# A change to a kernel

A Trainium2 kernel in raw Bass. Each change is traced through the code before it is run; then its result is given, and at the end why.

## The inputs

From the reference program:

~~~python
kernel_name = 'mk_hybrid_d2_jaxref_r8_c460b9'
~~~

The reference program's inputs, by name, type and shape:

~~~text
L0_attn_a_x: float32 [1, 2048, 256]
L0_attn_a_Wq: float32 [256, 256]
L0_attn_a_Wk: float32 [256, 256]
L0_attn_a_Wv: float32 [256, 256]
L0_attn_a_Wo: float32 [256, 256]
L0_attn_b_Wq: float32 [256, 256]
L0_attn_b_Wk: float32 [256, 256]
L0_attn_b_Wv: float32 [256, 256]
L0_attn_b_Wo: float32 [256, 256]
L0_ffn_w_gate: float32 [1024, 256]
L0_ffn_w_up: float32 [1024, 256]
L0_ffn_w_down: float32 [256, 1024]
L1_attn_a_W_attn: float32 [256, 768]
L1_attn_a_W_proj: float32 [256, 256]
L1_attn_a_lambda_q1: float32 [256]
L1_attn_a_lambda_k1: float32 [256]
L1_attn_a_lambda_q2: float32 [256]
L1_attn_a_lambda_k2: float32 [256]
L1_attn_b_Wkv: float32 [256, 64]
L1_attn_b_Wkup: float32 [64, 256]
L1_attn_b_Wvup: float32 [64, 256]
L1_attn_b_Wq: float32 [256, 256]
L1_attn_b_Wqr: float32 [256, 64]
L1_attn_b_Wkr: float32 [64, 64]
L1_attn_b_Wo: float32 [256, 256]
L1_ffn_weight: float32 [256, 256]
L1_ffn_scale: float32 [256]
~~~

## The kernel

This version passes the check below. Parts that the changes do not touch are left out, as marked.

~~~python
from contextlib import ExitStack
import numpy as np
import concourse.bass as bass
from concourse import mybir
F32 = mybir.dt.float32
BF16 = mybir.dt.bfloat16
I32 = mybir.dt.int32
ALU = mybir.AluOpType
ACT = mybir.ActivationFunctionType
AX = mybir.AxisListType
P = 128
T, D, HID = 2048, 256, 1024
H, DH = 16, 16
NB = T // P
CH = 512
NC = T // CH
BPC = CH // P
KD = D // P
HG = 4
NG = H // HG
W1 = 1024
PARTS = 3
SROWS = 6 * DH
MROW = SROWS
KROWS = SROWS + PARTS
ROPE = 64
LATENT = 64
LN_EPS = 1e-5
EPS = 1e-7
LOWEST = -3.0e38
LAMBDA_INIT = 0.2
DIFF_SCALE = (D // H // 2) ** -0.5
MAX_NORM = 0.99
LAG = 2
SETS = 3
RING2 = 3
class Count:
    def __init__(self, base=0):
        self.base, self.k = base, 0
    def next(self):
        self.k += 1
        return self.base + self.k
class Layer:
    def __init__(self, name, causal, zeros, rope, sem):
        self.name, self.causal, self.zeros, self.rope = name, causal, zeros, rope
        self.units = []
        self.chunk_last = []
        for c in range(NC):
            for sb in range(BPC * (c + 1) if causal else NB):
                self.units.append(("s", c, sb, max(0, sb - BPC * c) * P if causal else 0))
            if zeros:
                self.units += [("e", c, None, 0), ("m", c, None, 0)]
            self.chunk_last.append(len(self.units) - 1)
        self.jobs = []
        for tb in range(NB):
            end = (tb + 1) * P if causal else T
            for i, s0 in enumerate(range(0, end, W1)):
                w = min(W1, end - s0)
                self.jobs += [(j, tb, i, s0, w, causal and s0 + w == end) for j in range(HG)]
        self.tiles = [(tb, i, s0, w) for j, tb, i, s0, w, _ in self.jobs if j == 0] if rope else []
        full = [u for u, x in enumerate(self.units) if x[0] == "s" and x[3] == 0 and x[2] < BPC * x[1]]
        self.added = {full[len(full) * (2 * n + 1) // (2 * KEPT)]: n for n in range(KEPT)} if rope else {}
        self.exps = [u for u, x in enumerate(self.units) if x[0] != "m"]
        self.exp_no = {u: HG * n for n, u in enumerate(self.exps)}
        self.n_exp = HG * len(self.exps)
        self.masked = [u for u, x in enumerate(self.units) if x[0] == "m" or (x[0] == "s" and self.diagonal(u))]
        self.mask_no = {u: HG * n for n, u in enumerate(self.masked)}
        self.n_mask = HG * len(self.masked)
        self.n_unit = len(self.units)
        self.chunk_first = [0] + [u + 1 for u in self.chunk_last[:-1]]
        self.plan()
        ring = lambda steps: sum(s[0] in ("mtr", "otr") or (s[0] == "max" and s[2] == 0) for s in steps)
        self.r_first, self.r_stage = ring(self.first), ring(self.stage)
        assert self.r_first % 2 == 0 and self.r_stage % 2 == 0
        n_first = sum(s[0] == "neg" for s in self.first)
        self.chain_first = n_first * CHAIN_NEG
        self.chain_stage = NC * (CHAIN_NEG + CHAIN_OUT)
        s = lambda x: sem(f"{name}_{x}")
        self.stack_in = s("stack_in")
        self.max_rows_in = s("max_rows_in")
        self.rope_in = s("rope_in")
        self.slot_ready = s("slot_ready")
        self.slot_free = s("slot_free")
        self.neg_ready = s("neg_ready")
        self.score_ready = s("score_ready")
        self.rope_added = s("rope_added")
        self.exp_done = s("exp_done")
        self.mask_done = s("mask_done")
        self.pv_done = s("pv_done")
        self.out_saved = s("out_saved")
        self.v_ready = s("v_ready")
        self.suffix_ready = s("suffix_ready")
        self.chain = s("chain")
    def diagonal(self, u):
        kind, c, sb, off = self.units[u]
        return self.causal and kind == "s" and sb >= BPC * c
    def plan(self):
        width = lambda u: (CH - self.units[u][3]) / CH
        ones, chunk_end = [], {}
        for n, (j, tb, i, s0, w, diag) in enumerate(self.jobs):
            for x in range(0, w, CH):
                ones.append((min(CH, w - x) / CH + (0.2 if x + CH >= w else 0), ("max", n, x // CH)))
            if n + 1 == len(self.jobs) or self.jobs[n + 1][1] // BPC > tb // BPC:
                c = tb // BPC
                ones += [(0.5, ("neg", c)), (2.0, ("mtr", c))]
                chunk_end[c] = sum(x[0] for x in ones)
        total = sum(x[0] for x in ones)
        twos = []
        for u in range(self.n_unit + LAG):
            if u < self.n_unit and self.units[u][0] != "m":
                r = 4 if self.rope else 1
                if u in self.added:
                    r = 0.2
                twos += [(r * width(u), ("score", u, j)) for j in range(HG)]
            if u >= LAG:
                k = u - LAG
                at = len(twos) - 2 if twos[-1][1][:2] == ("score", u) else len(twos)
                twos.insert(at, (4.3 * width(k) if self.units[k][0] == "s" else 6.0, ("pv", k)))
        whole = sum(x[0] for x in twos)
        start, run = {}, 0.0
        for cost, step in twos:
            if step[0] == "score" and step[1] in self.chunk_first and step[2] == 0:
                start[self.chunk_first.index(step[1])] = run / whole
            run += cost
        lead = max(chunk_end[c] - start[c] * total for c in range(NC)) + MARGIN * total
        n_lead, run = 0, 0.0
        while run < lead:
            run += ones[n_lead][0]
            n_lead += 1
        slots = lambda k: sum(s[0] == "mtr" or (s[0] == "max" and s[2] == 0) for _, s in ones[:k])
        while slots(n_lead) % 2 or (ones[n_lead][1][0] == "max" and ones[n_lead][1][2] > 0) or ones[n_lead][1][0] == "mtr":
            n_lead += 1
        self.first = [s + (0,) for _, s in ones[:n_lead]]
        def merge(ahead):
            steps, late, run, given, at = [], [], 0.0, 0.0, 0
            for cost, step in twos:
                while at < len(ahead) and (given < (run + cost / 2) / whole * total or late):
                    if late and not (ahead[at][1][0] == "max" and ahead[at][1][2] > 0):
                        break
                    given += ahead[at][0]
                    steps.append(ahead[at][1])
                    at += 1
                if late and late[0][0] <= run:
                    steps.append(late.pop(0)[1])
                steps.append(step)
                run += cost
                if step[0] == "pv" and step[1] in self.chunk_last:
                    c = self.chunk_last.index(step[1])
                    steps.append(("save", c))
                    late.append((run + 6.0, ("otr", c)))
            steps += [s for _, s in ahead[at:]]
            return steps + [s for _, s in late]
        rest = [(x, s + (0,)) for x, s in ones[n_lead:]]
        self.stage = merge(rest + [(x, s + (1,)) for x, s in ones[:n_lead]])
        self.last = merge(rest)
KEPT = 16
AR_RING = 3
AR_OUT = 4
MARGIN = 0.04
CHAIN_NEG = 4
CHAIN_OUT = 1
def build(nc, a, out):
    nc.disable_value_cache = True
    ctx = ExitStack()
    with ctx:
        def sb(name, shape, dt=F32):
            return ctx.enter_context(nc.sbuf_tensor(name, shape, dt))
        def sem(name):
            return ctx.enter_context(nc.semaphore(name))
        X = sb("X", [P, NB, D])
        HT = sb("HT", [P, NC, KD, CH])
        ON = HT[:].rearrange("p c k t -> p (c k t)").rearrange("p (b d) -> p b d", d=D)
        VALL = sb("VALL", [P, NB, D])
        VG = sb("VG", [P, NB, HG, 2 * DH])
        QF = sb("QF", [P, 2 * HG * T // 2])
        KF = sb("KF", [P, 2 * HG * T // 2])
        QS = QF[:].bitcast(BF16)
        KS = KF[:].bitcast(BF16)
        PF = sb("PF", [P, SETS * HG * CH])
        PT = PF[:].rearrange("p (u j t) -> p u j t", u=SETS, j=HG)
        WA = sb("WA", [P, 6144])
        WB = sb("WB", [P, 4096])
        WC = sb("WC", [P, 3072])
        MASKS = sb("MASKS", [P, 2, W1], BF16)
        JUNK = sb("JUNK", [P, W1], BF16)
        OS = sb("OS", [P, CH])
        IDF = sb("IDF", [P, P])
        IDB = sb("IDB", [P, P], BF16)
        ONE = sb("ONE", [P, 1])
        ONESEL = sb("ONESEL", [P, P], BF16)
        MP = sb("MP", [P, 2, NC, HG, BPC])
        MX = sb("MX", [P, 2, HG, BPC])
        NM = sb("NM", [P, HG, PARTS, BPC], BF16)
        MR = sb("MR", [P, P], BF16)
        RZ = sb("RZ", [P, BPC, HG])
        ST = sb("ST", [P, BPC, 6])
        MV = sb("MV", [P, BPC, 2])
        NW = sb("NW", [P, 8, BPC])
        LAM = sb("LAM", [P, 8])
        QSC = sb("QSC", [P, 1])
        SEL = sb("SEL", [P, 2])
        PS = ctx.enter_context(nc.psum_tensor("PS", [P, 8 * CH], F32))
        bank = lambda b, n=CH, o=0: PS[:, b * CH + o:b * CH + o + n]
        GT = QF[:, 0:4096].rearrange("p (m t) -> p m t", t=CH)
        LNH = QF[:, 4096:6144].rearrange("p (x b d) -> p x b d", x=2, d=D)
        OT = QF[:, 6144:8192].rearrange("p (x k t) -> p x k t", x=2, k=KD)
        TH = PF[:, 0:1024].rearrange("p (x t) -> p x t", x=2)
        TA = PF[:, 1024:2048].rearrange("p (x t) -> p x t", x=2)
        Y2 = PF[:, 2048:3072].rearrange("p (b d) -> p b d", d=D)
        CUM = PF[:, 2048:4096].rearrange("p (x k t) -> p x k t", x=2, k=KD)
        CKV = PF[0:LATENT, 3072:4096].rearrange("p (x t) -> p x t", x=2)
        VH = PF[:, 4096:5120].rearrange("p (k t) -> p k t", k=KD)
        VS = PF[:, 5120:6144].rearrange("p (x t) -> p x t", x=2)
        STG = PF[:, 4096:5632].bitcast(BF16).rearrange("p (x i t) -> p x i t", x=2, i=PARTS)
        COS = KF[0:ROPE, 4096:4096 + T]
        SIN = KF[0:ROPE, 4096 + T:4096 + 2 * T]
        RA = WA[0:ROPE, 5120:6144].rearrange("p (x t) -> p x t", x=2)
        WGT = WA[:, 0:2048].rearrange("p (k m) -> p k m", k=KD)
        WUT = WA[:, 2048:4096].rearrange("p (k m) -> p k m", k=KD)
        WDT = WA[:, 4096:6144].rearrange("p (m d) -> p m d", d=D)
        sq = lambda w, o: w[:, o:o + KD * D].rearrange("p (k n) -> p k n", k=KD)
        W0 = {x: sq(WB, 512 * i) for i, x in enumerate(("q", "k", "v", "o"))}
        WL = {x: sq(WB, 2048 + 512 * i) for i, x in enumerate(("q", "k", "v", "o"))}
        WAT = WB[:, 0:1536].rearrange("p (k n) -> p k n", k=KD)
        W1A = {"q": sq(WB, 1536), "k": sq(WB, 2048), "v": WAT[:, :, 2 * D:3 * D], "o": sq(WB, 2560)}
        FG = WC[:, 0:2048].rearrange("p (b j d) -> p b j d", b=NB, j=HG)
        W2 = {"q": sq(WC, 0), "o": sq(WC, 512)}
        WN = sq(WC, 1024)
        SCALE = WC[:, 1536:1792]
        WKV = WC[:, 1792:1920].rearrange("p (k n) -> p k n", k=KD)
        WQR = [WC[:, 1920 + 128 * i:2048 + 128 * i].rearrange("p (k n) -> p k n", k=KD) for i in range(2)]
        WKR = [WC[0:LATENT, 2176 + 64 * i:2240 + 64 * i] for i in range(2)]
        WKUP = WC[0:LATENT, 2304:2560]
        WVUP = WC[0:LATENT, 2560:2816]
        RS = WA[:, 0:5120].bitcast(BF16).rearrange("p (i t) -> p i t", t=T)
        AR = [WA[:, 5120:6144], WC[:, 1792:2816], MASKS[:].rearrange("p i s -> p (i s)").bitcast(F32)]
        XT = X[:].rearrange("p b d -> p (b d)")
        ARK = [w[:, n * CH:(n + 1) * CH] for w in (WB, XT) for n in range(KEPT // 2)]
        ARS = PF[:, 0:AR_OUT * W1].rearrange("p (n s) -> p n s", n=AR_OUT)
        ROPE_Q, ROPE_K = (0, 1, 2), (3, 3, 4)
        NAT = {"gate": QF[:, 0:2048].rearrange("p (m d) -> p m d", d=D),
               "up": QF[:, 2048:4096].rearrange("p (m d) -> p m d", d=D),
               "down": QF[:, 6144:8192].rearrange("p (r m) -> p r m", r=KD)}
        NATL = {x: PF[:, 2048 + 512 * i:2048 + 512 * (i + 1)].rearrange("p (e d) -> p e d", e=KD) for i, x in enumerate(("q", "k", "v", "o"))}
        LV = WC[:, 2048:3072].rearrange("p (i d) -> p i d", d=D)
        L0 = Layer("a", True, True, False, sem)
        L1 = Layer("b", False, False, False, sem)
        L2 = Layer("c", True, False, True, sem)
        scr = {(L.name, w): nc.dram_tensor(f"parts_{L.name}_{w}", (PARTS, D, T), BF16, kind="Internal").ap()
               for L in (L0, L1, L2) for w in "qk"}
        scr_x = nc.dram_tensor("residual", (P, NB, D), F32, kind="Internal").ap()
        scr_ar = nc.dram_tensor("rope_scores", (NB, P, T), F32, kind="Internal").ap()
        scr_r = {w: nc.dram_tensor(f"rope_parts_{w}", (PARTS, ROPE, T), BF16, kind="Internal").ap() for w in "qk"}
        x_in = sem("x_in")
        x_ins = [x_in] + [sem(f"x_in{c}") for c in range(1, NC)]
        w_nat_in = sem("w_nat_in")
        w0_in = sem("w0_in")
        w1_in = sem("w1_in")
        w2_in = sem("w2_in")
        lam_in = sem("lam_in")
        rope_tab_in = sem("rope_tab_in")
        const_ready = sem("const_ready")
        gp = sem("gp")
        d_ready, d_free = sem("d_ready"), sem("d_free")
        a_ready, a_free = sem("a_ready"), sem("a_free")
        tanh_ready = sem("tanh_ready")
        v_used = sem("v_used")
        norm_ready = sem("norm_ready")
        split_ready = sem("split_ready")
        middle_ready = sem("middle_ready")
        parts_ready = sem("parts_ready")
        parts_out = [sem("parts_out0"), sem("parts_out1")]
        n2_ready, n2_tanh = sem("n2_ready"), sem("n2_tanh")
        lam_dots, lam_exp, lam_done = sem("lam_dots"), sem("lam_exp"), sem("lam_done")
        perm_done = sem("perm_done")
        l1w_free = sem("l1w_free")
        out_dma = sem("out_dma")
        vc = sem("vc")
        x_done = sem("x_done")
        x_out, x_back = sem("x_out"), sem("x_back")
        ar_out = [sem(f"ar_out{i}") for i in range(AR_OUT)]
        ar_in = [sem(f"ar_in{i}") for i in range(AR_RING)]
        att = {"A": L0, "B": L1, "C": L2}
        def each(*kinds):
            return [(k, c) for k in kinds for c in range(NC)]
        def wave(*kinds):
            return [(kinds[i], c) for t in range(2 * len(kinds) + NC) for i in range(len(kinds)) for c in [t - 2 * i] if 0 <= c < NC]
        start = wave("in", "p0")
        start.insert(start.index(("p0", 0)) + 1, ("wt", 0))
        PROGRAM = [("in", start), ("A", None), ("", wave("o0", "ffn", "lin", "ffn") + each("p1")), ("B", None),
                   ("", wave("o1", "hyp", "p2") + each("ar")), ("C", None), ("", wave("o2", "hypout"))]
        HAS_NORM = {"in", "o0", "ffn", "lin", "o1", "hyp", "o2"}
        OUTW = {"o0": W0["o"], "o1": W1A["o"], "o2": W2["o"], "lin": WL["o"]}
        PROJ = {"p0": (L0, W0, T ** -0.5), "p1": (L1, W1A, None), "p2": (L2, W2, (DH + ROPE) ** -0.5)}
        N_TRANSPOSED = 16
        BANKS = {"in": (0, 0), "wt": (0, N_TRANSPOSED), "p0": (4, 2), "p1": (4, 2), "p2": (8, 3), "o0": (2, 2), "o1": (2, 2), "o2": (2, 2),
                 "ffn": (18, 0), "lin": (6, 2), "hyp": (2, 0), "hypout": (2, 0)}
        ar_banks = lambda c: (BPC * (c + 1), sum(L2.units[u][1] == c for u in L2.added))
        D_COUNT, A_COUNT, HT_AT = {}, {}, []
        NORM_OF = {}
        d_total, a_total = 0, 0
        for kind, steps in PROGRAM:
            if steps is None:
                D_COUNT[kind], A_COUNT[kind] = d_total, a_total
                continue
            pending = False
            for i, (k, c) in enumerate(steps):
                steps[i] = (k, c, d_total, a_total)
                d_banks, a_banks = ar_banks(c) if k == "ar" else BANKS[k]
                d_total += d_banks
                a_total += a_banks
                if k == "wt":
                    wt_done = a_total
                if pending:
                    a_total += KD
                    HT_AT.append(a_total)
                pending = k in HAS_NORM
                if pending:
                    NORM_OF[k, c] = len(HT_AT)
        L_KEY = {"a": "A", "b": "B", "c": "C"}
        block = ctx.enter_context(nc.Block())
        STACK_DMAS = 16 * 12
        ROW_DMAS = 16 * HG
        PARTS_ORDER = [("q", 0), ("q", 1), ("k", 0), ("k", 1)]
        N_CONST = 8
        passed = {n: sem(f"passed_{n}") for n in ("sp", "pool", "dve")}
        def settled(name, engine):
            engine.sem_inc(passed[name], 1)
        @block.sync
        def _(sp):
            xv = a["x"].rearrange("o (b p) d -> p (o b) d", p=P)
            for c in range(NC):
                sp.dma_start(X[:, BPC * c:BPC * (c + 1), :], xv[:, BPC * c:BPC * (c + 1), :]).then_inc(x_ins[c], 16)
            km = lambda w: w.rearrange("(k p) n -> p k n", p=P)
            for x in ("q", "k", "v", "o"):
                sp.dma_start(W0[x], km(a["L0a_" + x])).then_inc(w0_in, 16)
            sp.dma_start(NAT["gate"], km(a["gate"])).then_inc(w_nat_in, 16)
            sp.dma_start(NAT["up"], km(a["up"])).then_inc(w_nat_in, 16)
            sp.dma_start(NAT["down"], km(a["down"])).then_inc(w_nat_in, 16)
            for x in ("q", "k", "v", "o"):
                sp.dma_start(NATL[x], km(a["L0b_" + x])).then_inc(w_nat_in, 16)
            for i, x in enumerate(("lq1", "lk1", "lq2", "lk2")):
                sp.dma_start(LV[:, i, :], a[x].partition_broadcast(P)).then_inc(lam_in, 16)
            sp.dma_start(SEL[:], a["rows"]).then_inc(lam_in, 16)
            parts = Count()
            parts_at = {}
            def parts_to_dram(dst, rows):
                n = parts.next() - 1
                sp.wait_ge(parts_ready, n + 1)
                sp.dma_start(dst, STG[0:rows, n % 2, :, :]).then_inc(parts_out[n % 2], 16)
            def project(kind, c):
                L = PROJ[kind][0]
                t = slice(c * CH, (c + 1) * CH)
                for w, e in PARTS_ORDER:
                    parts_to_dram(scr[L.name, w][:, e * P:(e + 1) * P, t].rearrange("i f t -> f i t"), P)
                if L.rope:
                    for w in "qk":
                        parts_to_dram(scr_r[w][:, :, t].rearrange("i f t -> f i t"), ROPE)
                parts_at[L.name, c] = parts.k
# ... lines 360 to 363 left out
            def load_stacks(L, group, parity, t=slice(0, T)):
                def rows(w, i):
                    x = scr[L.name, w][i, bass.ds(group * (HG * DH), HG * DH), t]
                    return x.rearrange("(j d) t -> d j t", d=DH)
                for dst, w, order in ((QS, "q", (0, 0, 0, 1, 1, 2)), (KS, "k", (0, 1, 2, 0, 1, 0))):
                    for n, i in enumerate(order):
                        x = dst[n * DH:(n + 1) * DH, bass.ds(parity * (HG * T), HG * T)]
                        sp.dma_start(x.rearrange("d (j t) -> d j t", j=HG)[:, :, t], rows(w, i)).then_inc(L.stack_in, 16)
            def load_chunk(L, c):
                for i in range(2):
                    sp.wait_ge(parts_out[i], 16 * ((parts_at[L.name, c] + 1 - i) // 2))
                if c > 0:
                    sp.wait_ge(L.stack_in, c * STACK_DMAS)
                load_stacks(L, 0, 0, slice(c * CH, (c + 1) * CH))
            def max_rows(L, parity, c, ring):
                sp.wait_ge(L.slot_free, ring)
                settled("sp", sp)
                n = PARTS * BPC
                for j in range(HG):
                    dst = QS[MROW:KROWS, bass.ds(parity * (HG * T) + (j * T + c * CH), CH)]
                    sp.dma_start(dst.rearrange("i (n t) -> i n t", t=P), MR[j * n:(j + 1) * n, :]).then_inc(L.max_rows_in, 16)
            def ar_load(L, n):
                tb, i, s0, w = L.tiles[n]
                sp.dma_start(AR[n % AR_RING][:, 0:w], scr_ar[tb, :, s0:s0 + w]).then_inc(ar_in[n % AR_RING], 16)
            def rows_of(L, steps, group, base, more=True):
                ring = 0
                for step in steps:
                    if step[0] in ("mtr", "otr") or (step[0] == "max" and step[2] == 0):
                        ring += 1
                    if step[0] == "mtr":
                        max_rows(L, (group + step[2]) & 1, step[1], base + ring)
                    if L.rope and step[0] == "max" and L.jobs[step[1]][0] == HG - 1 and (step[2] + 1) * CH >= L.jobs[step[1]][4]:
                        n = step[1] // HG + AR_RING
                        if more or n < len(L.tiles):
                            sp.wait_ge(L.slot_free, base + ring)
                            settled("sp", sp)
                            ar_load(L, n % len(L.tiles))
            def rope_tiles(L, c, d0):
                if c == 0:
                    load_chunk(L, NC - 1)
                    rq, rk = scr_r["q"], scr_r["k"]
                    for i, (top, bottom) in enumerate(((rq[0], rq[0]), (rq[1], rq[1]), (rq[0], rq[2]), (rk[0], rk[1]), (rk[2], rk[0]))):
                        sp.dma_start(RS[0:ROPE, i, :], top).then_inc(L.rope_in, 16)
                        sp.dma_start(RS[ROPE:P, i, :], bottom).then_inc(L.rope_in, 16)
                for n, (tb, i, s0, w) in enumerate(L.tiles):
                    if tb // BPC == c:
                        d0 += (w + CH - 1) // CH
                        sp.wait_ge(d_free, d0)
                        sp.dma_start(scr_ar[tb, :, s0:s0 + w], ARS[:, n % AR_OUT, 0:w]).then_inc(ar_out[n % AR_OUT], 16)
            def attention(L):
                if not L.rope:
                    load_chunk(L, NC - 1)
                sp.wait_ge(L.stack_in, NC * STACK_DMAS)
                load_stacks(L, 1, 1)
                if L.rope:
                    for i in range(AR_OUT):
                        sp.wait_ge(ar_out[i], 16 * len(L.tiles[i::AR_OUT]))
                    for n in range(AR_RING):
                        ar_load(L, n)
                rows_of(L, L.first, 0, 0)
                with sp.Fori(0, NG - 2) as g:
                    rows_of(L, L.stage, g, g * L.r_stage + L.r_first)
                    sp.wait_ge(L.pv_done, (g + 1) * L.n_unit)
                    sp.wait_ge(L.stack_in, (g + (NC + 1)) * STACK_DMAS)
                    settled("sp", sp)
                    load_stacks(L, g + 2, g & 1)
# ... lines 430 to 432 left out
                if L.rope:
                    sp.wait_ge(L.rope_added, NG * HG * KEPT)
                    for c in range(NC):
                        b = slice(BPC * c, BPC * (c + 1))
                        sp.dma_start(X[:, b, :], scr_x[:, b, :]).then_inc(x_back, 16)
            for kind, steps in PROGRAM:
# ... lines 439 to 455 left out
                for k, c, d0, a0 in steps:
# ... lines 457 to 472 left out
                    if k == "hypout":
                        sp.wait_ge(x_done, c + 1)
                        ov = out.rearrange("o (b p) d -> p (o b) d", p=P)
                        sp.dma_start(ov[:, BPC * c:BPC * (c + 1), :], X[:, BPC * c:BPC * (c + 1), :]).then_inc(out_dma, 16)
            sp.wait_ge(out_dma, 16 * NC)
        @block.gpsimd
        def _(pool):
            g_ = nc.gpsimd
            order = Count()
            def link(ins):
                ins.then_inc(gp, 1)
                pool.wait_ge(gp, order.next())
            consts = Count()
            def constant(ins):
                ins.then_inc(const_ready, 1)
                pool.wait_ge(const_ready, consts.next())
# ... lines 489 to 503 left out
            def split(rows):
                n = parts.next() - 1
                pool.wait_ge(middle_ready, n + 1)
                g_.tensor_tensor(STG[0:rows, n % 2, 2, :], TA[0:rows, n % 2, :], STG[0:rows, n % 2, 1, :], ALU.subtract)\
                    .then_inc(parts_ready, 1)
            def stage(L, g):
# ... lines 510 to 515 left out
                for step in L.stage:
                    if step[0] != "score":
                        continue
                    _, u, j = step
# ... lines 520 to 541 left out
            for kind, steps in PROGRAM:
                if steps is None:
                    L = att[kind]
# ... lines 545 to 566 left out
        def _(pe):
            mm = nc.tensor.matmul
            nd, na = Count(), Count()
            def d_bank():
                n = nd.next() - 1
                if n >= 4:
                    pe.wait_ge(d_free, n - 3)
                return n % 4
            def a_bank():
                n = na.next() - 1
                if n >= 4:
                    pe.wait_ge(a_free, n - 3)
                return 4 + n % 4
            def over_k(dst, left, right, n=KD):
                for k in range(n):
                    ins = mm(dst, left(k), right(k), start=k == 0, stop=k == n - 1)
                return ins
            def rope_product(dst, left, l0, m, right, r0, n, start=True):
                for r in range(3):
                    ins = mm(dst, RS[:, left[r], l0:l0 + m], RS[:, right[r], r0:r0 + n], start=start and r == 0, stop=r == 2)
                return ins
# ... lines 588 to 606 left out
            def norm_transposes(n):
                pe.wait_ge(norm_ready, n + 1)
                for k in range(KD):
                    b = a_bank()
                    for i in range(BPC):
                        ins = nc.tensor.transpose(bank(b, P, i * P), LNH[:, n % 2, i, k * P:(k + 1) * P], IDF[:])
                    ins.then_inc(a_ready, 1)
            def token_major(left, right, n_k, ring, ready, wide=2):
                for h in range(BPC // 2):
                    b = ring()
                    for i in range(2):
                        ins = over_k(bank(b, D, i * D), lambda k: left(k, 2 * h + i), right, n_k)
                    ins.then_inc(ready, 1)
            def main(k, c, d0, a0):
# ... lines 621 to 627 left out
                if k in ("p0", "p1"):
                    L, W, _ = PROJ[k]
# ... lines 630 to 637 left out
                if k == "p2":
                    L, W, _ = PROJ[k]
# ... lines 640 to 684 left out
                if k == "ar":
                    if c == 0:
                        pe.wait_ge(L2.rope_in, 16 * 10)
                    for tb, i, s0, w in L2.tiles:
                        if tb // BPC != c:
                            continue
                        for x in range(s0, s0 + w, CH):
                            b, width = d_bank(), min(CH, s0 + w - x)
                            rope_product(bank(b, width), ROPE_Q, tb * P, P, ROPE_K, x, width).then_inc(d_ready, 1)
                    for u in L2.added:
                        if L2.units[u][1] == c:
                            rope_product(bank(a_bank()), ROPE_K, L2.units[u][2] * P, P, ROPE_Q, c * CH, CH).then_inc(a_ready, 1)
                if k in ("hyp", "hypout"):
                    token_major(lambda kk, i: HT[:, c, kk, blk(i)], lambda kk: WN[:, kk, :], KD, d_bank, d_ready)
            def max_piece(L, n, x, slot, off):
                j, tb, i, s0, w, diag = L.jobs[n]
                s0, width = s0 + x * CH, min(CH, w - x * CH)
                ins = mm(bank(slot + x, width), QS[0:SROWS, off + j * T + tb * P:off + j * T + (tb + 1) * P],
                         KS[0:SROWS, off + j * T + s0:off + j * T + s0 + width], start=True, stop=True)
                if (x + 1) * CH >= w:
                    ins.then_inc(L.slot_ready, 1)
            def attention_steps(L, steps, group, base):
                ring = Count(base)
                for step in steps:
                    if step[0] in ("mtr", "otr") or (step[0] == "max" and step[2] == 0):
                        n = ring.next()
                        if n > 2:
                            pe.wait_ge(L.slot_free, n - 2)
                        slot = (n - 1) % 2 * 2
                    if step[0] == "max":
                        _, job, x, nxt = step
                        tb = L.jobs[job][1]
                        if x == 0 and group + nxt > 0 and job == 0:
                            pe.wait_ge(L.stack_in, (NC + group + nxt) * STACK_DMAS)
                        if x == 0 and group + nxt == 0 and tb % BPC == 0 and L.jobs[job - 1][1] != tb:
                            pe.wait_ge(L.stack_in, (tb // BPC + 1 if L.causal else NC) * STACK_DMAS)
                        max_piece(L, job, x, slot, (group + nxt) % 2 * HG * T)
                    if step[0] == "mtr":
                        pe.wait_ge(L.neg_ready, (group + step[2]) * NC + step[1] + 1)
                        dst = bank(slot).bitcast(BF16)[0:PARTS * HG * BPC, 0:P]
                        nc.tensor.transpose(dst, NM[:].rearrange("p j i n -> p (j i n)"), IDB[:]).then_inc(L.slot_ready, 1)
                    if step[0] == "otr":
                        pe.wait_ge(L.out_saved, group * NC + (step[1] + 1))
                        for i in range(BPC):
                            ins = nc.tensor.transpose(bank(slot, P, i * P), OS[:, i * P:(i + 1) * P], IDF[:])
                        ins.then_inc(L.slot_ready, 1)
                    if step[0] == "score":
                        _, u, j = step
                        kind, c, sb_, off = L.units[u]
                        off2 = group % 2 * HG * T + j * T
                        if u in L.chunk_first and j == 0:
                            pe.wait_ge(L.max_rows_in, (group * NC + c + 1) * ROW_DMAS)
                        n = L.exp_no[u] + j
                        if n >= RING2:
# ... lines 739 to 743 left out
                        else:
                            k = KS[0:KROWS, off2 + sb_ * P:off2 + (sb_ + 1) * P]
                            rope = L.rope and u not in L.added
                            ins = mm(dst, k, q, start=True, stop=not rope)
                            if rope:
                                ins = rope_product(dst, ROPE_K, sb_ * P, P, ROPE_Q, c * CH + off, CH - off, start=False)
                        ins.then_inc(L.score_ready, 1)
                    if step[0] == "pv":
                        u = step[1]
                        kind, c, sb_, off = L.units[u]
                        first, last = u == 0 or u - 1 in L.chunk_last, u in L.chunk_last
                        if first and c == 0:
                            pe.wait_ge(L.v_ready, group * 4 + 1)
# ... lines 757 to 760 left out
                        if first and c > 0:
                            pe.wait_ge(L.out_saved, group * NC + c)
                        if kind == "m" or L.diagonal(u):
                            pe.wait_ge(L.mask_done, group * L.n_mask + (L.mask_no[u] + HG))
                        else:
                            pe.wait_ge(L.exp_done, group * L.n_exp + (L.exp_no[u] + HG))
                        pieces = [(off, CH)] if kind == "s" else [(i * P, (i + 1) * P) for i in range(BPC)]
                        for i, (t0, t1) in enumerate(pieces):
                            for j in range(HG):
                                V = VG[:, sb_, j, :] if kind == "s" else (FG if kind == "e" else VG)[:, BPC * c + i, j, :]
# ... lines 771 to 773 left out
            def attention(L):
                pe.wait_ge(d_free, D_COUNT[L_KEY[L.name]])
                pe.wait_ge(a_free, A_COUNT[L_KEY[L.name]])
                pe.wait_ge(const_ready, N_CONST)
                attention_steps(L, L.first, 0, 0)
                for g in range(NG - 1):
                    attention_steps(L, L.stage, g, g * L.r_stage + L.r_first)
                g = NG - 1
                attention_steps(L, L.last, g, g * L.r_stage + L.r_first)
                pe.wait_ge(L.slot_free, NG * L.r_stage)
                pe.wait_ge(L.out_saved, NG * NC)
            pe.wait_ge(const_ready, 1)
            norms = Count()
# ... lines 787 to 805 left out
        def _(act):
# ... lines 807 to 809 left out
            def take(dst, src_of, scale=1.0, rows=P):
                n = na.next() - 1
                act.wait_ge(a_ready, n + 1)
                src = src_of(4 + n % 4)
                if scale == 1.0:
                    return sc.copy(dst, src)
                return sc.mul(dst, src, scale)
            def weight_copies():
                for w in (WGT, WUT):
                    for k in range(KD):
                        for m in range(2):
                            take(w[:, k, m * CH:(m + 1) * CH], bank).then_inc(a_free, 1)
                for m in range(4):
                    take(WDT[:, 2 * m:2 * m + 2, :], lambda b: bank(b).rearrange("p (m d) -> p m d", d=D)).then_inc(a_free, 1)
                for w in ("q", "k", "v", "o"):
                    take(WL[w], lambda b: bank(b).rearrange("p (k e) -> p k e", k=KD)).then_inc(a_free, 1)
            def main(k, c, d0, a0):
# ... lines 827 to 848 left out
                if k == "ffn":
                    for m in range(HID // P):
                        n = c_tanh.next()
                        act.wait_ge(d_ready, d0 + 2 * m + 1)
                        if n > 2:
                            act.wait_ge(d_free, gates[n - 3])
                        gates.append(d0 + 2 * m + 1)
                        sc.activation(TH[:, n % 2, :], bank((d0 + 2 * m) % 4), ACT.Tanh, scale=0.5).then_inc(tanh_ready, 1)
                if k == "ar":
                    if c == 0:
                        act.wait_ge(x_out, 16 * NC)
                    for u, n in L2.added.items():
                        if L2.units[u][1] == c:
                            take(ARK[n], bank).then_inc(a_free, 1)
# ... lines 863 to 866 left out
            def middle_part(rows):
                n = parts.next() - 1
                act.wait_ge(split_ready, n + 1)
                sc.copy(STG[0:rows, n % 2, 1, :], TA[0:rows, n % 2, :]).then_inc(middle_ready, 1)
            def norm_copies(c):
                for k in range(KD):
                    take(HT[:, c, k, :], bank).then_inc(a_free, 1)
            gates = []
            for kind, steps in PROGRAM:
                if steps is None:
                    L = att[kind]
# ... lines 878 to 880 left out
                    if L.rope:
                        for i in range(AR_OUT):
                            act.wait_ge(ar_out[i], 16 * len(L.tiles[i::AR_OUT]))
                    with act.Fori(0, NG) as g:
                        for u in L.exps:
                            for j in range(HG):
                                n = L.exp_no[u] + j
                                off = L.units[u][3]
                                if u in L.added:
                                    act.wait_ge(L.rope_added, g * (HG * len(L.added)) + (HG * L.added[u] + j + 1))
                                else:
                                    act.wait_ge(L.score_ready, g * L.n_exp + (n + 1))
# ... lines 893 to 905 left out
        def _(dve):
# ... lines 907 to 910 left out
            def link(*ins):
                for i in ins:
                    i.then_inc(vc, 1)
                    order.k += 1
                dve.wait_ge(vc, order.k)
            def bank_in():
                n = nd.next() - 1
                dve.wait_ge(d_ready, n + 1)
                return n % 4
            def rsqrt(dst, src, tmp):
                link(v.tensor_scalar(dst.bitcast(I32), src.bitcast(I32), 1, None, ALU.logical_shift_right))
                link(v.tensor_scalar(dst.bitcast(I32), dst.bitcast(I32), -1.0, float(0x5F3759DF), ALU.mult, ALU.add))
                for _ in range(4):
                    link(v.scalar_tensor_tensor(out=tmp, in0=dst, scalar=-0.5, in1=src, op0=ALU.mult, op1=ALU.mult))
                    link(v.tensor_tensor(tmp, tmp, dst, ALU.mult))
                    link(v.scalar_tensor_tensor(out=dst, in0=tmp, scalar=1.5, in1=dst, op0=ALU.add, op1=ALU.mult))
            norms = Count()
            def norm(c):
                n = norms.next() - 1
                link(*[v.bn_stats(ST[:, i, :], X[:, BPC * c + i, :]) for i in range(BPC)])
                link(*[v.bn_aggr(MV[:, i, :], ST[:, i, :]) for i in range(BPC)])
                link(v.tensor_scalar(NW[:, 0, :], MV[:, :, 1], LN_EPS, None, ALU.add))
                rsqrt(NW[:, 1, :], NW[:, 0, :], NW[:, 2, :])
                if n >= 2:
                    dve.wait_ge(a_free, HT_AT[n - 2])
                for i in range(BPC):
                    ins = v.tensor_scalar(LNH[:, n % 2, i, :], X[:, BPC * c + i, :], MV[:, i, 0:1], NW[:, 1, i:i + 1],
                                          ALU.subtract, ALU.mult)
                ins.then_inc(norm_ready, 1)
            def residual(c):
                for h in range(2):
                    b = bank_in()
                    x = X[:, BPC * c + 2 * h:BPC * c + 2 * h + 2, :]
                    ins = v.tensor_tensor(x, bank(b).rearrange("p (b d) -> p b d", d=D), x, ALU.add)
                    ins.then_inc(d_free, 1)
                    order_x(ins)
            def order_x(ins):
                dve.wait_ge(d_free, nd.k)
            def parts(rows, n):
                if n >= 2:
                    dve.wait_ge(parts_out[n % 2], 16 * (n // 2))
                link(v.tensor_copy(STG[0:rows, n % 2, 0, :], TH[0:rows, n % 2, :]))
                v.tensor_tensor(TA[0:rows, n % 2, :], TH[0:rows, n % 2, :], STG[0:rows, n % 2, 0, :], ALU.subtract)\
                    .then_inc(split_ready, 1)
            def main(k, c, d0, a0):
# ... lines 956 to 985 left out
                if k in ("o0", "o1", "o2"):
                    if (k, c) == ("o2", 0):
                        dve.wait_ge(x_back, 16 * NC)
                    residual(c)
                if k == "ffn":
# ... lines 991 to 1001 left out
                if k == "lin":
# ... lines 1003 to 1017 left out
                    residual(c)
                    if c == NC - 1:
                        v.tensor_copy(NW[:, 6, 0:1], ONE[:]).then_inc(l1w_free, 1)
                if k == "ar":
# ... lines 1022 to 1034 left out
                if k in ("hyp", "hypout"):
# ... lines 1036 to 1058 left out
                    for i in range(BPC):
                        x = X[:, BPC * c + i, :]
                        done.append(v.scalar_tensor_tensor(out=x, in0=Y2[:, i, :], scalar=NW[:, 7, i:i + 1], in1=x,
                                                           op0=ALU.mult, op1=ALU.add))
                    if k == "hypout":
# ... lines 1064 to 1067 left out
            def attention_steps(L, steps, group, base, chain_base):
                ring, chain = Count(base), Count(chain_base)
                def clink(ins):
                    ins.then_inc(L.chain, 1)
                    dve.wait_ge(L.chain, chain.next())
                for step in steps:
                    if step[0] in ("mtr", "otr") or (step[0] == "max" and step[2] == 0):
                        n = ring.next()
                        slot = (n - 1) % 2 * 2
                        if step[0] != "max":
                            dve.wait_ge(L.slot_ready, n)
                    if step[0] == "max" and (step[2] + 1) * CH >= L.jobs[step[1]][4]:
# ... lines 1080 to 1083 left out
                        if L.rope:
# ... lines 1085 to 1087 left out
                            if j == 0:
                                dve.wait_ge(ar_in[a % AR_RING], 16 * ((group + step[3]) * (len(L.tiles) // AR_RING) + a // AR_RING + 1))
                            ins = v.tensor_tensor_reduce(out=JUNK[:, 0:w], in0=src, in1=AR[a % AR_RING][:, 0:w], scale=1.0,
                                                         scalar=LOWEST, op0=ALU.add, op1=ALU.max, accum_out=dst)
# ... lines 1092 to 1100 left out
                        ins.then_inc(L.slot_free, 1)
                    if step[0] == "score" and step[1] in L.added:
                        _, u, j = step
                        e = L.exp_no[u] + j
                        dve.wait_ge(L.score_ready, group * L.n_exp + e + 1)
                        b = bank(4 + e % RING2)
                        v.tensor_tensor(b, b, ARK[L.added[u]], ALU.add).then_inc(L.rope_added, 1)
                    if step[0] == "neg":
                        c = step[1]
# ... lines 1110 to 1115 left out
                        v.tensor_tensor(NM[:, :, 2], MX[:, 1], NM[:, :, 1], ALU.subtract).then_inc(L.neg_ready, 1)
                    if step[0] == "mtr":
                        count = (group + step[2]) * NC + step[1]
                        if count > 0:
                            dve.wait_ge(L.max_rows_in, count * ROW_DMAS)
# ... lines 1121 to 1133 left out
            def lambdas():
                dve.wait_ge(lam_in, 16 * 5)
                link(*[v.tensor_tensor_reduce(out=JUNK[:, i * D:(i + 1) * D], in0=LV[:, 2 * i, :], in1=LV[:, 2 * i + 1, :], scale=1.0, scalar=0.0,
                                              op0=ALU.mult, op1=ALU.add, accum_out=LAM[:, i:i + 1]) for i in range(2)])
                v.tensor_copy(LAM[:, 4:6], LAM[:, 0:2]).then_inc(lam_dots, 1)
                dve.wait_ge(lam_exp, 1)
                link(v.tensor_tensor(LAM[:, 6:7], LAM[:, 2:3], LAM[:, 3:4], ALU.subtract))
                link(v.tensor_scalar(LAM[:, 6:7], LAM[:, 6:7], LAMBDA_INIT, -DIFF_SCALE, ALU.add, ALU.mult))
                link(v.tensor_scalar(LAM[:, 7:8], SEL[:, 0:1], DIFF_SCALE, None, ALU.mult))
                v.scalar_tensor_tensor(out=QSC[:], in0=SEL[:, 1:2], scalar=LAM[:, 6:7], in1=LAM[:, 7:8], op0=ALU.mult,
                                       op1=ALU.add).then_inc(lam_done, 1)
            def attention(L):
                link(v.memset(MP[:], LOWEST))
                if L.rope:
                    dve.wait_ge(a_free, A_COUNT[L_KEY[L.name]])
                attention_steps(L, L.first, 0, 0, 0)
                for g in range(NG - 1):
                    attention_steps(L, L.stage, g, g * L.r_stage + L.r_first, g * L.chain_stage + L.chain_first)
                g = NG - 1
                attention_steps(L, L.last, g, g * L.r_stage + L.r_first, g * L.chain_stage + L.chain_first)
# ... lines 1154 to 1168 left out
_NAMES = {"x": "L0_attn_a_x", "L0a_q": "L0_attn_a_Wq", "L0a_k": "L0_attn_a_Wk", "L0a_v": "L0_attn_a_Wv", "L0a_o": "L0_attn_a_Wo",
# ... lines 1170 to 1175 left out
def _shape_constants():
    inv = (1.0 / np.power(np.float32(10000.0), np.arange(0, ROPE, 2, dtype=np.float32) / np.float32(ROPE))).astype(np.float32)
    angle = np.outer(inv, np.arange(T, dtype=np.float32)).astype(np.float32)
    cos, sin = np.cos(angle).astype(np.float32), np.sin(angle).astype(np.float32)
    first = (np.arange(P) % DH < DH // 2).astype(np.float32)
    return {"cos": np.concatenate([cos, cos]), "sin": np.concatenate([-sin, sin]), "rows": np.stack([first, 1 - first], 1)}
def kernel(**inputs):
    import concourse.bacc as bacc
    from concourse.bass_utils import run_bass_kernel_spmd
    nc = bacc.Bacc("TRN2", target_bir_lowering=False, num_devices=1)
    given = {k: np.ascontiguousarray(inputs[n]) for k, n in _NAMES.items()}
    given.update(_shape_constants())
    arrays = {f"in_{k}": np.ascontiguousarray(x) for k, x in given.items()}
    aps = {k: nc.dram_tensor(f"in_{k}", x.shape, mybir.dt.from_np(x.dtype), kind="ExternalInput").ap() for k, x in given.items()}
    out = nc.dram_tensor("out_0", (1, T, D), F32, kind="ExternalOutput").ap()
    build(nc, aps, out)
    return run_bass_kernel_spmd(nc, [arrays], core_ids=[0]).results[0]["out_0"]
~~~

## The check

Each version is built for the chip and then run in the instruction-level simulator with its race detector on. The run must end, and the outputs must be finite and agree with the reference within bounds. A version can fail by a data race, a semaphore race, a deadlock, NaN or inf, wrong values, a read of memory that it has not written, or a refusal by the build. The simulator fills memory that was never written with NaN and refuses most reads of bytes that still belong to an earlier tile. The race detector takes semaphore waits and drains, with what follows from them, as order. Queue order serves between TensorE's matmuls and transposes, except in the row-tile case below; on another engine it does not order a compute instruction's write after an earlier compute instruction's read, whatever the distance. It also counts as data races, when nothing orders them, two engines on one PSUM bank and 32-partition quadrant, reads included; two matmuls from different row tiles of one tiling mode into one bank and quadrant; and two Pool instructions in which different Q7 cores both read or both write the same 16 partitions, the cores being counted from each operand's start partition. A wait on an engine's compute instruction covers its earlier compute instructions. Most reads of SBUF or PSUM bytes last written under another tensor's name are refused, padding included.

## Change 1, to the kernel above

~~~diff
--- before.py
+++ after.py
@@ -110,7 +110,7 @@
             if u < self.n_unit and self.units[u][0] != "m":
                 r = 4 if self.rope else 1
                 if u in self.added:
-                    r = 0.2
+                    r = 1
                 twos += [(r * width(u), ("score", u, j)) for j in range(HG)]
             if u >= LAG:
                 k = u - LAG
@@ -133,8 +133,9 @@
         self.first = [s + (0,) for _, s in ones[:n_lead]]
         def merge(ahead):
             steps, late, run, given, at = [], [], 0.0, 0.0, 0
+            work = sum(x for x, _ in ahead) + HG * len(self.added) + NC * (SAVE_WORK + OTR_WORK)
             for cost, step in twos:
-                while at < len(ahead) and (given < (run + cost / 2) / whole * total or late):
+                while at < len(ahead) and (given < (run + cost / 2) / whole * work or late):
                     if late and not (ahead[at][1][0] == "max" and ahead[at][1][2] > 0):
                         break
                     given += ahead[at][0]
@@ -142,17 +143,22 @@
                     at += 1
                 if late and late[0][0] <= run:
                     steps.append(late.pop(0)[1])
+                    given += OTR_WORK
                 steps.append(step)
+                if step[0] == "score" and step[1] in self.added:
+                    given += 1
                 run += cost
                 if step[0] == "pv" and step[1] in self.chunk_last:
                     c = self.chunk_last.index(step[1])
                     steps.append(("save", c))
+                    given += SAVE_WORK
                     late.append((run + 6.0, ("otr", c)))
             steps += [s for _, s in ahead[at:]]
             return steps + [s for _, s in late]
         rest = [(x, s + (0,)) for x, s in ones[n_lead:]]
         self.stage = merge(rest + [(x, s + (1,)) for x, s in ones[:n_lead]])
         self.last = merge(rest)
+SAVE_WORK, OTR_WORK = 1.0, 0.8
 KEPT = 16
 AR_RING = 3
 AR_OUT = 4
~~~

### Trace

1. Hunks in order.
 - `plan`: an added unit's score cost goes from 0.2 to 1. This changes `whole`, `start` and `lead` of L2 only.
 - `merge`: a new `work` replaces `total` as the pacing target.
 - `merge`: `given` also grows by OTR_WORK at a late otr, by 1 per added score and by SAVE_WORK at a save.
 - Module constants SAVE_WORK = 1.0 and OTR_WORK = 0.8.
 No buffer, bank or semaphore is renamed. Only the order of the step lists `stage` and `last` moves. The names are module globals, read when `Layer` is built, so they are defined.

2. Which order matters? At a chunk's first score PE executes `pe.wait_ge(L.max_rows_in, (group * NC + c + 1) * ROW_DMAS)`. The printed increment is in `max_rows`, which sp runs at the `mtr` step after `sp.wait_ge(L.slot_free, ring)`. That slot needs PE's own transpose at `mtr`. So mtr(c) must precede score(first of c) in every list.

3. Costs of `ones` for L0 (causal). Max widths are 136. There are 96 jobs at 0.2, giving 19.2, and neg plus mtr give 10. `total` = 165.2. Chunk ends are 15.7, 47.4, 98.3 and 165.2.

4. Costs of `twos` for L0 (r = 1, with e and m units). Chunk c costs 33.2c + 36.75, so `whole` = 346.2. With LAG = 2, the pv of e and m (12) is still outstanding at a chunk start. Starts are 0, 24.75, 94.7 and 197.85, or fractions 0, 0.0715, 0.2735 and 0.5715.

5. Lead for L0: chunk 3 gives 165.2 - 94.4 = 70.8, the maximum. Adding 0.04 * 165.2 = 6.6 gives about 77.4. The slot-parity loop adds at most a few units. `rest` therefore sums to about 87.8 or slightly less, and all of it, ending with mtr(3), must be issued before chunk 3's first score.

6. Is `stage` still fast enough? There `ahead` sums to 165.2 and `work` = 165.2 + 0 + 7.2 = 172.4. At chunk 3, 0.5715 * 172.4 = 98.5. Two saves and two otrs take 3.6, leaving 94.9 against 87.8. At chunk 2, 47.2 - 1.8 = 45.4 against 98.3 - 77.4 = 20.9. Both hold, so groups 0 to 2 keep the order.

7. Is `last` fast enough? `self.last = merge(rest)` passes only `rest`. The old condition still used `total`: 0.5715 * 165.2 = 94.4, above 87.8. Now `work = sum(x for x, _ in ahead) + ...` = 87.8 + 7.2 = 95.0. At chunk 3's first score the target is 0.5715 * 95.0 = 54.3, less 3.6, or about 50.7 of ahead work issued. About 37 units, with neg(3) and mtr(3) at the very end, are still unissued. A few units of lead overshoot cannot cover that, nor can one max job finished under the `late` rule. Chunk 2 is covered: about 24 against 20.9. Thus score(first of chunk 3) comes before mtr(3) in `L0.last`.

8. Run it for group 3. ROW_DMAS = 64. PE waits for (12 + 3 + 1) * 64 = 1024. Fifteen mtr steps have run before that point, so the semaphore reaches 960. The sixteenth `max_rows` needs `slot_free` for a ring slot that PE fills only after this score. PE is held in program order, sp and DVE wait on PE, and no other printed line raises `max_rows_in`.

9. L2, briefly. Added units number 3, 5 and 8 in chunks 1 to 3; `whole` = 498.2 and start(3) = 0.595. Lead is about 73.4 and rest 91.8. In `stage`, `work` = 236.4: 140.7 - 35.6 = 105.1, enough. In `last`, `work` = 163: 97.0 - 35.6 = 61.4, short again. It is met later than layer a.

10. Could a race come first? The ring waits `n - 2`, the `clink` chain and the DMA waits count along the same list on every engine, so reordering keeps their pairing. `r_first` and `r_stage` stay even: parity is forced by the `slots(n_lead) % 2` loop, and the stage contents are a full set. Parts of `attention_steps` are left out and are not judged.

11. Weighing: the step 7 shortfall is fixed by arithmetic and holds on every schedule, first in layer a's last head group. The forecast is a hang with PE waiting on `a_max_rows_in` for 1024.

Verdict before the run: it deadlocks (chance of passing: 4 in 100).

### Result

The version deadlocked.

~~~text
DeadlockException: Deadlock detected!
simulate(): machine quiescent with 12 timeline(s) still parked — deadlock:
  Core 0: PE waits for SP, SP waits for DVE, DVE waits for PE.
  The program has branches, so an instruction said to be still to come may never run.
  Core 0: PE is stuck at I-7606 (EventSemaphore, just before kernel.py:753): a_max_rows_in (Sem101) is 960 and must be >= 1024. SP I-691 (DMACopy, kernel.py:390) would add 16, but comes 1 instruction after I-690, where SP is stuck; 3 more instructions would add to it.
  Core 0: SP is stuck at I-690 (EventSemaphore, just before kernel.py:390): a_slot_free (Sem104) is 397 and must be >= 415. DVE I-25898 (TensorReduce, kernel.py:1106) would add 1, but DVE is stuck at it; 18 more instructions would add to it.
  Core 0: DVE is stuck at I-25898 (TensorReduce, kernel.py
~~~

## Trying a fix

Steps 7 and 8 found it: PE holds `a_max_rows_in` at 960 against 1024, while SP's `a_slot_free` is 397 of 415; the message is cut in DVE's part. `last` must be paced against `total`, as `stage` is, in all three layers, keeping the new charges.

~~~diff
--- before.py
+++ after.py
@@ -134,5 +134,5 @@
         def merge(ahead):
             steps, late, run, given, at = [], [], 0.0, 0.0, 0
-            work = sum(x for x, _ in ahead) + HG * len(self.added) + NC * (SAVE_WORK + OTR_WORK)
+            work = total + HG * len(self.added) + NC * (SAVE_WORK + OTR_WORK)
             for cost, step in twos:
                 while at < len(ahead) and (given < (run + cost / 2) / whole * work or late):
~~~

`last` now places `rest` exactly as `stage` does. At chunk 3 the issued work is about 94.9 against 87.8 in layer a, 215.7 against 202.3 in layer b and 105.1 against 91.8 in layer c; earlier chunks also clear their bounds. `stage` itself is unchanged, since its `ahead` sums to `total`. The remaining risk is a reordering hazard of layers b or c in left-out lines, which the first hang hid; it looks small. Chance of passing: 88 in 100.

The patched version passed the check.

The run confirms that all three layers end and that the output agrees with the reference; the patched version was not run on a chip. Pacing `last` by `total` cures the fault and keeps the new charges, giving up only the slower spread in `last`. "must be paced against `total`" is too strong: a guard in `merge` before each chunk's first score would also serve. In layer b, "202.3" leaves out the parity overshoot; `rest` is about 198.9.

## Why change 1 failed

The rule, from the code: an instruction must not wait, on an in-order stream, for work that depends on a later one of the same stream. Before the change, `lead` and the pacing in `merge` both used `total`, so the lead computed from `chunk_end` and `start` also protected `last`. The cyclic semaphore waits are in the program itself, so a chip would hang too (not run).

The trace in hindsight. Step 7 decided it, and step 8's arithmetic holds. Step 2's "in every list" is too strict: a group's first `mtr` steps stand in `first` or in the previous group's `stage`, so the order must hold over the lists as they run in turn. The first result settles that neither the parity overshoot nor the `late` rule covers the gap. Step 9's layer c shortfall was never reached by a run; the patched version removes it by the new `work`. The trace did not count layer b: its `last` would issue about 148 of 199 by chunk 3, also short and also not run. Step 10 leans partly on left-out lines of `attention_steps`, and says so; the patched version's pass agrees with it.

To carry over. When a change alters the pacing of a merged step list shared by several engines, recount for each list, the shortened last one included, that every producer step still precedes the consumer that waits on it.
